# A change to a kernel

A Trainium2 kernel in Tile. Each change is traced through the code before it is run; then its result is given, and at the end why.

## The inputs

The reference program's inputs, by name, type and shape:

~~~text
x: float32 [64, 256, 256]
adj: float32 [64, 256, 256]
L0_gnn_theta: float32 [256, 256]
L0_gnn_W_h: float32 [256, 256]
L0_gnn_W_t: float32 [256, 256]
L0_gnn_b_t: float32 [256]
L0_ffn_W_ih: float32 [1024, 256]
L0_ffn_W_hh: float32 [1024, 256]
L0_ffn_b_ih: float32 [1024]
L0_ffn_b_hh: float32 [1024]
L0_ffn_W_lin: float32 [2, 256]
L0_ffn_b_lin: float32 [2]
L0_ffn_fw_att: float32 [1, 256]
L0_ffn_bw_att: float32 [1, 256]
L1_gnn_W: float32 [256, 256]
L1_gnn_b: float32 [256]
L1_ffn_Wt: float32 [1024, 256]
L1_ffn_bt: float32 [1024]
L1_ffn_sl_cvx: float32 [1024, 8]
L1_ffn_of_cvx: float32 [1024, 8]
L1_ffn_sl_ccv: float32 [1024, 8]
L1_ffn_of_ccv: float32 [1024, 8]
L1_ffn_alpha: float32 [1024]
L1_ffn_Wc: float32 [256, 1024]
L1_ffn_bc: float32 [1024]
L1_ffn_Wg: float32 [256, 1024]
L1_ffn_bg: float32 [1024]
L1_ffn_Wd: float32 [1024, 256]
L1_ffn_bd: float32 [256]
~~~

## The kernel

This version passes the check below. Parts that the changes do not touch are left out, as marked.

~~~python
import math
from contextlib import ExitStack
import concourse.bass as bass
import concourse.tile as tile
from concourse import mybir
from concourse.masks import make_identity
from concourse._compat import with_exitstack
F32 = mybir.dt.float32
F32R = mybir.dt.float32r
BF16 = mybir.dt.bfloat16
I16 = mybir.dt.int16
I32 = mybir.dt.int32
# ... lines 13 to 16 left out
PSUM = bass.MemoryType.PSUM
DRAM = bass.MemoryType.DRAM
P = 128
# ... lines 20 to 30 left out
RANKS = [rank for rank, count in RANK_COUNTS for _ in range(count)]
# ... lines 32 to 34 left out
HINGES = HRANKS[0]
BIG = 1e30
TINY = 1e-12
class Plan:
    class Op:
        def __init__(self, engine, cost, run, needs, at, takes, gives, moved):
# ... lines 41 to 43 left out
            self.ready, self.after, self.behind = 0.0, [], []
            for op in needs:
                op.after.append(self)
    def __init__(self, bufs, far, landing):
        self.bufs, self.far, self.landing = bufs, far, landing
        self.ops, self.last = [], {}
    def add(self, engine, cost, run, needs=(), at=0.0, takes=(), gives=(), moved=0.0, line=None):
        op = self.Op(engine, cost, run, needs, at, takes, gives, moved)
        if line is not None:
            if line in self.last:
                self.last[line].behind.append(op)
# ... lines 55 to 57 left out
        self.ops.append(op)
        return op
    def in_order(self):
        held, slots, until, freed = {}, {}, {}, {}
# ... lines 62 to 64 left out
        waiting = {op.engine: [] for op in self.ops}
        free = dict.fromkeys(waiting, 0.0)
        for op in self.ops:
            if op.left == 0:
                waiting[op.engine].append(op)
# ... lines 70 to 79 left out
        for _ in range(len(self.ops)):
            best = None
            for ops in waiting.values():
                for op in ops:
                    start = start_of(op)
                    if start is not None:
                        key = (start, op.at, op.nth)
                        if best is None or key < best[0]:
                            best = key, op
            (start, _, _), op = best
# ... lines 90 to 94 left out
            for key in op.takes:
                slots[key[0]].append(key)
# ... lines 97 to 104 left out
            for then in op.after + op.behind:
                then.left -= 1
                if then.left == 0:
                    waiting[then.engine].append(then)
            yield op
@with_exitstack
def kernel_body(ctx: ExitStack, tc: tile.TileContext, a: dict, out: bass.AP):
    nc = tc.nc
    B, N, D = a["x"].shape
    H = D
    K = D // P
    NC = N // P
    FF = a["Wt"].shape[0]
    NF = FF // P
    NP = a["sl_cvx"].shape[1]
    NG = 4 * H // P
    assert K == 2 and NC == 2
    const = ctx.enter_context(tc.tile_pool(name="const", bufs=1))
    dram = ctx.enter_context(tc.tile_pool(name="dram", bufs=1, space=DRAM))
    ident = const.tile([P, P], F32, name="ident")
    make_identity(nc, ident)
    ident_b = const.tile([P, P], BF16, name="ident_b")
    nc.vector.tensor_copy(ident_b, ident)
# ... lines 128 to 131 left out
    ones = const.tile([P, N], F32, name="ones")
# ... lines 133 to 135 left out
    BPB = min(8, B)
    NBLK = B // BPB
    TOK = BPB * N
    NT = B * NC
# ... lines 140 to 143 left out
    dis = const.tile([P, NT], F32, name="dis")
    NPR = 4 + 3 * HINGES
    odd = const.tile([P, NF], F32, name="odd")
    prm = const.tile([P, NF, NPR], F32, name="prm")
    num_f = const.tile([P, P], F32, name="num_f")
    with tc.tile_pool(name="num", bufs=1) as pool:
# ... lines 150 to 162 left out
    x1_d = dram.tile([B, N, D], F32, name="x1_d")
# ... lines 164 to 167 left out
    wT_d = dram.tile([D, FF], F32, name="wT_d")
    x2_d = dram.tile([B, N, D], F32, name="x2_d")
    tot_d = dram.tile([B, D], F32, name="tot_d")
    def token_rows(t):
        return t.rearrange("(c p) d -> p c d", p=P)
    def pay_rows(b, of=pay_d):
        blk, n0 = divmod(b * N, NB * P)
        return token_rows(of[blk][n0 : n0 + N, :])
# ... lines 176 to 194 left out
    def transposed(psum, x, b):
        pt = psum.tile([P, 2, 2 * P], F32, name=f"pt_{b}", tag="pt")
        for i in range(2):
            for j in range(2):
                nc.tensor.transpose(
                    pt[:, j, i * P : (i + 1) * P], x[:, i, j * P : (j + 1) * P], ident
                )
        return pt
    ew_d = dram.tile([P, NF, D + 1], BF16, name="ew_d")
    ewT_d = dram.tile([P, K, FF], BF16, name="ewT_d")
    unit_d = dram.tile([FF, 4 * D + NPR], F32, name="unit_d")
    wc_d = dram.tile([D, FF], F32, name="wc_d")
    wg_d = dram.tile([D, FF], F32, name="wg_d")
    wd_d = dram.tile([FF, D], F32, name="wd_d")
    keep_ctx = ExitStack()
    kp = keep_ctx.enter_context(tc.tile_pool(name="kp", bufs=1))
    w_max = kp.tile([P, NF], F32, name="w_max")
    w_min = kp.tile([P, NF], F32, name="w_min")
    def room_of(pool, ranks):
        bins = ranks[0] + 1
        room = pool.tile([P, bins], F32, name=f"room_{bins}")
        for i, n in enumerate(range(bins - 1, -1, -1)):
            nc.gpsimd.memset(room[:, i : i + 1], float(sum(r > n for r in ranks) * P))
        return room
    def sort(sp, psum, need, room, over, tag):
# ... lines 220 to 236 left out
        for j in cols:
            pt = psum.tile([P, 512], F32, name=f"pt_{tag}_{j.start}", tag="pc")
            pt = pt[:, : j.stop - j.start]
            nc.tensor.matmul(pt, ones_b, hot_c[:, j], start=True, stop=True)
            nc.vector.tensor_copy(tot_c[:, j], pt)
# ... lines 242 to 248 left out
        for j in cols:
            pt = psum.tile([P, 512], F32, name=f"pw_{tag}_{j.start}", tag="pc")
            pt = pt[:, : j.stop - j.start]
            nc.tensor.matmul(pt, earlier, hot_c[:, j], start=True, stop=True)
            nc.vector.tensor_tensor(pos_c[:, j], pos_c[:, j], pt, ALU.add)
        nc.vector.tensor_tensor(pos, pos, hot, ALU.mult)
        at = sp.tile([P, nb], F32, name=f"at_{tag}", tag="at")
# ... lines 256 to 264 left out
        pp = psum.tile([P, 2, nb], F32, name=f"pp_{tag}", tag="pc")
        ch = min(nb, 16)
        for i0 in range(0, nb, ch):
            some = slice(i0, i0 + ch)
            rhot = sp.tile([P, ch, P], BF16, name=f"rhot_{tag}_{i0}", tag=f"rhot{i0 // ch % 2}")
            nc.vector.tensor_tensor(
                rhot,
                row[:, some].unsqueeze(2).to_broadcast([P, ch, P]),
# ... lines 273 to 275 left out
            thot = sp.tile([P, ch, 2, nb], BF16, name=f"thot_{tag}_{i0}", tag=f"thot{i0 // ch % 2}")
            nc.vector.tensor_tensor(
                thot[:, :, 0, :],
                til[:, some].unsqueeze(2).to_broadcast([P, ch, nb]),
# ... lines 280 to 282 left out
            nc.vector.tensor_tensor(
                thot[:, :, 1, :],
                thot[:, :, 0, :],
                num_f[:, some].unsqueeze(2).to_broadcast([P, ch, nb]),
# ... lines 287 to 305 left out
    with tc.tile_pool(name="b0", bufs=1) as wp, tc.tile_pool(name="psb", bufs=1, space=PSUM) as psb:
        bias = wp.tile([6, 4 * P], F32, name="bias")
        part = wp.tile([6, 4 * P], F32, name="part")
        cols = wp.tile([P, 2, NG], F32, name="cols")
        for i, n in enumerate(("b_ih", "b_hh")):
# ... lines 311 to 315 left out
        for g in range(4):
            nc.tensor.transpose(
                pb[:, g * P : (g + 1) * P],
                thrice[:, 2 * g : 2 * g + 2, :].rearrange("p j i -> p (j i)"),
                ident,
# ... lines 321 to 327 left out
        def thirds(rows_b, b, part, nth):
            for i in range(3):
                nc.vector.tensor_copy(rows_b, b)
                if i < 2:
                    nc.vector.tensor_tensor(part, b, rows_b, ALU.subtract)
                    later = wp.tile([nth.shape[0], 1], F32, name=f"later_{i}", tag=f"later{nth.shape[0]}")
                    nc.vector.tensor_scalar(later, nth, float(i), None, ALU.is_gt)
                    nc.vector.tensor_tensor(part, part, b, ALU.subtract)
                    nc.vector.tensor_scalar(part, part, later, None, ALU.mult)
                    nc.vector.tensor_tensor(b, b, part, ALU.add)
        thirds(bias6, bias, part, nth)
        nc.vector.tensor_scalar(halves, num_f[:6, :], float(B), None, ALU.is_ge)
        nc.vector.tensor_scalar(halves, halves, second, None, ALU.is_equal)
        b_t = wp.tile([3, D], F32, name="b_t")
        nc.scalar.dma_start(b_t, a["b_t"][0].partition_broadcast(3))
        thirds(b_t3, b_t, part[:3, :D], rows[:3, 0:1])
        b_d = wp.tile([3, D], F32, name="b_d")
        nc.scalar.dma_start(b_d, a["bd"].partition_broadcast(3))
        thirds(b_d3[:, 0, :], b_d, part[:3, :D], rows[:3, 0:1])
# ... lines 347 to 352 stand in the diff
        tc.tile_pool(name="p1", bufs=2) as p1,
        tc.tile_pool(name="l1", bufs=4) as l1,
        tc.tile_pool(name="a1", bufs=3) as a1,
        tc.tile_pool(name="e1", bufs=1) as e1,
        tc.tile_pool(name="u1", bufs=2) as u1,
        tc.tile_pool(name="s1", bufs=4) as s1,
        tc.tile_pool(name="ps_t1", bufs=2, space=PSUM) as ps_t,
        tc.tile_pool(name="ps_f1", bufs=1, space=PSUM) as ps_f,
        tc.tile_pool(name="ps_m1", bufs=1, space=PSUM) as ps_m,
        tc.tile_pool(name="ps_a1", bufs=1, space=PSUM) as ps_a,
        tc.tile_pool(name="ps_d1", bufs=1, space=PSUM) as ps_d,
    ):
        w_thh = wp.tile([P, K, 2 * D], F32, name="w_thh")
# ... lines 366 to 369 left out
        class Batch0:
            def __init__(self, b):
                self.b = b
            def load(self):
                b = self.b
                self.x = l1.tile([P, NC, D], F32, name=f"x_{b}", tag="x")
                self.adjT = a1.tile([P, NC, N], F32, name=f"adjT_{b}", tag="adjT")
                nc.sync.dma_start(self.x, token_rows(a["x"][b]))
                nc.sync.dma_start(self.adjT, token_rows(a["adjT"][b]))
            def enter(self):
                b = self.b
                self.absT = p1.tile([P, NC, N], F32, name=f"absT_{b}", tag="absT")
                nc.scalar.activation(self.absT, self.adjT, AF.Abs)
                self.mom = moments(s1, self.x, b)
            def turn(self):
# ... lines 385 to 399 left out
                pt = transposed(ps_t, xn, b)
                self.xnT = p1.tile([P, K, N], F32, name=f"xnT_{b}", tag="xnT")
                nc.vector.tensor_copy(self.xnT, pt)
            def weigh(self):
                b = self.b
                def product(t, w, row=None):
                    for c in range(NC):
                        if row is not None:
                            nc.tensor.matmul(t[:, c, :], ones_b[:3, :], row, start=True, stop=False)
                        for k in range(K):
                            nc.tensor.matmul(
# ... lines 411 to 413 left out
                                start=(k == 0 and row is None),
# ... lines 415 to 425 left out
                nc.scalar.copy(self.het, pf[:, :, D:])
                pg = ps_m.tile([P, NC, D], F32, name=f"pg_{b}", tag="pg")
                product(pg, w_t, b_t3)
                self.th = e1.tile([P, NC, D], F32, name=f"th_{b}", tag="th")
                nc.scalar.activation(self.th, pg, AF.Tanh, scale=0.5)
            def spread(self):
# ... lines 432 to 447 left out
                nc.scalar.copy(rowsum[:, b * NC : (b + 1) * NC], pa[:, :, D])
                nc.vector.tensor_tensor(o, o, self.het, ALU.subtract)
                nc.vector.scalar_tensor_tensor(o, self.th, 1.0, o, ALU.add, ALU.mult)
# ... lines 451 to 456 left out
            def add(self):
                b = self.b
                x1 = self.x1 = p1.tile([P, NC, D], F32, name=f"x1_{b}", tag="x1")
                nc.vector.scalar_tensor_tensor(x1, self.e, -1.0, self.o, ALU.add, ALU.add)
                nc.sync.dma_start(token_rows(x1_d[b]), x1)
                self.mom = moments(s1, x1, f"1_{b}", "1")
            def leave(self):
                b = self.b
                xn = normalised(p1, self.x1, *self.mom, f"1_{b}")
                pt = transposed(ps_t, xn, f"1_{b}")
                nc.scalar.copy(XT[:, :, :, b], pt)
# ... lines 468 to 471 left out
        def unit_rows(f, j):
            return unit_d[f * P : (f + 1) * P, j * D : (j + 1) * D]
        def unit_tile(f):
# ... lines 475 to 478 left out
            for j, n in ((1, "Wc"), (2, "Wg")):
                w_k = u1.tile([P, K, P], F32, name=f"{n}_{f}", tag="w_k")
                nc.sync.dma_start(
                    w_k, a[n].rearrange("(k p) f -> p k f", p=P)[:, :, f * P : (f + 1) * P]
                )
                pt = ps_t.tile([P, K, P], F32, name=f"p{n}_{f}", tag="pt")
                for k in range(K):
                    nc.tensor.transpose(pt[:, k, :], w_k[:, k, :], ident)
                w_k = u1.tile([P, K, P], F32, name=f"{n}T_{f}", tag="w_k")
                nc.vector.tensor_copy(w_k, pt)
                nc.sync.dma_start(unit_rows(f, j), w_k.rearrange("p k f -> p (k f)"))
            top = u1.tile([P, 1], F32, name=f"w_top_{f}", tag="w_top")
            nc.vector.tensor_reduce(w_max[:, f : f + 1], w_f, AX.X, ALU.max)
            nc.vector.tensor_reduce(w_min[:, f : f + 1], w_f, AX.X, ALU.min)
            nc.vector.tensor_scalar(top, w_max[:, f : f + 1], -BETA, SHIFT, ALU.mult, ALU.add)
            ew_f = u1.tile([P, D + 1], BF16, name=f"ew_f{f}", tag="ew_f")
            nc.gpsimd.memset(ew_f[:, D : D + 1], 1.0)
            nc.scalar.activation(ew_f[:, :D], w_f, AF.Exp, scale=BETA, bias=top)
            nc.sync.dma_start(ew_d[:, f, :], ew_f)
            pe = ps_t.tile([P, K, P], BF16, name=f"pew_{f}", tag="pt")
            for k in range(K):
                nc.tensor.transpose(pe[:, k, :], ew_f[:, k * P : (k + 1) * P], ident_b)
            ewT_f = u1.tile([P, K, P], BF16, name=f"ewT_f{f}", tag="ewT_f")
            nc.vector.tensor_copy(ewT_f, pe)
# ... lines 503 to 508 stand in the diff
                if 0 <= i - late < B:
                    getattr(batches[i - late], piece)()
    TS = 4
    with (
        tc.tile_pool(name="w2", bufs=1) as wp,
        tc.tile_pool(name="p2", bufs=3) as p2,
        tc.tile_pool(name="y2", bufs=2) as y2,
        tc.tile_pool(name="q2", bufs=1) as q2,
        tc.tile_pool(name="q3", bufs=3) as q3,
        tc.tile_pool(name="e2", bufs=1) as ep,
        tc.tile_pool(name="ps_e2", bufs=1, space=PSUM) as ps_e,
        tc.tile_pool(name="ps_g2", bufs=1, space=PSUM) as ps_g,
        tc.tile_pool(name="ps_h2", bufs=1, space=PSUM) as ps_h,
# ... lines 522 to 536 stand in the diff
        w_lin = wp.tile([P, 2, P], F32, name="w_lin")
        lin_d = dram.tile([2, K, P], F32, name="lin_d")
        for i in range(2):
            nc.sync.dma_start(lin_d[i], a["W_lin"][:, :, i].rearrange("p k -> k p"))
        for j in range(2):
            for i in range(2):
                nc.sync.dma_start(w_lin[j * B : (j + 1) * B, i, :], lin_d[i, j].partition_broadcast(B))
        w_more = w_lin[:, 1, :]
        nc.vector.tensor_tensor(w_more, w_more, w_lin[:, 0, :], ALU.subtract)
        twin = wp.tile([P, P], F32, name="twin")
        for j in range(2):
            nc.vector.tensor_tensor(twin[:, j * B : (j + 1) * B], ident[:, :B], ident[:, B:], ALU.add)
        fw = wp.tile([P, P], F32, name="fw")
        bw = wp.tile([P, P], F32, name="bw")
        for n, t in (("fw", fw), ("bw", bw)):
            row_d = dram.tile([K, P], F32, name=f"{n}_d")
            nc.sync.dma_start(row_d, a[n].rearrange("p k -> k p"))
            for j in range(2):
                nc.sync.dma_start(t[j * B : (j + 1) * B, :], row_d[j].partition_broadcast(B))
        def gates_of(w, k, j):
            return w[:, k, :].rearrange("p (g j u) -> p j g u", g=4, j=2)[:, j]
        IFO, G, IF, O = (slice(*i) for i in ((0, 3), (3, 4), (0, 2), (2, 3)))
        bank_ifo, bank_g = (
            [ps_g.tile([P, 4, P], F32, name=f"{n}_{i}") for i in range(2)] for n in ("gates_ifo", "gates_g")
        )
        b_all = wp.tile([P, 4, P], F32, name="b_all")
        def bank(t, which):
            if which is G:
                return bank_g[t % 2][:, 0:1, :]
            return bank_ifo[t % 2][:, which, :]
        def add_to_gates(t, by, w, k, which):
            to = bank(t, which)
            for j in range(2):
                nc.tensor.matmul(
                    to[j * B : (j + 1) * B],
                    by,
                    gates_of(w, k, j)[:, which],
                    start=False,
                    stop=False,
                    tile_position=(0, j * B),
                    skip_group_check=True,
                )
        def project(t, *pieces):
            for k, which in pieces:
                add_to_gates(t, XT[:, k, t, :], w_ih, k, which)
        def steps(t, j):
            return slice(t, t + TS), slice(j * P, (j + 1) * P)
        def x1_steps(t):
            x1 = q3.tile([P, TS, P], F32, name=f"x1s_{t}", tag="x1s")
            for j in range(2):
                nt, du = steps(t, j)
                nc.sync.dma_start(x1[j * B : (j + 1) * B, :, :], x1_d[:, nt, du])
            return x1
        def over_steps(t):
            return t.unsqueeze(1).to_broadcast([P, TS, P])
        def summed(t, h, more):
            nonlocal sums
            x1 = x1_of.pop(0)
            if t + 2 * TS < N:
                x1_of.append(x1_steps(t + 2 * TS))
            yield
            pl = ps_l.tile([P, TS], F32, name=f"pl_{t}", tag="pl")
            nc.tensor.matmul(pl, twin, more, start=True, stop=True)
            was, sums = sums, y2.tile([P, TS + 1, P], F32, name=f"sums_{t}", tag="sums")
            if was is None:
                nc.vector.memset(sums[:, 0, :], 0.0)
# ... lines 603 to 609 stand in the diff
            def add_step(i):
                nc.vector.scalar_tensor_tensor(
                    pre[:, i + 1, :], h[:, i, :], g[:, i : i + 1], pre[:, i, :], ALU.mult, ALU.add
                )
            add_step(0)
            add_step(1)
# ... lines 616 to 621 stand in the diff
            nc.vector.tensor_tensor(x1, x1, w, ALU.add)
            yield
            w = q2.tile([P, TS, P], F32, name=f"wb_{t}", tag="w")
            nc.vector.tensor_tensor(w, pre[:, 1:, :], over_steps(bw), ALU.mult)
            yield
            nc.vector.tensor_tensor(x1, x1, w, ALU.subtract)
            for j in range(2):
                nt, du = steps(t, j)
                nc.sync.dma_start(x2_d[:, nt, du], x1[j * B : (j + 1) * B, :, :])
        for t in range(2):
            nc.tensor.matmul(bank(t, IF), halves, bias6[:, : 2 * P], start=True, stop=True)
            nc.tensor.matmul(
                bank(t, O), halves, bias6[:, 3 * P :], start=False, stop=True, skip_group_check=True
            )
            nc.tensor.matmul(bank(t, G), halves, bias6[:, 2 * P : 3 * P], start=True, stop=True)
# ... lines 637 to 707 stand in the diff
        nc.vector.tensor_scalar(rowsum, rowsum, 1.0, None, ALU.add)
        nc.vector.tensor_scalar(dis, rowsum, 0.0, None, ALU.is_equal)
# ... lines 710 to 716 stand in the diff
        cols = {}
        for n in ("bt", "alpha", "bc", "bg"):
            cols[n] = small(f"e_{n}", NF)
            nc.sync.dma_start(cols[n], a[n])
        z_lo, z_hi = small("z_lo", NF), small("z_hi", NF)
        for z, w, x in ((z_lo, w_min, LARGEST[0]), (z_hi, w_max, LARGEST[1])):
            V.tensor_tensor(z, w, cols["bt"], ALU.add)
            V.tensor_scalar(z, z, x, None, ALU.add)
        share = small("share", 2, NF)
        nc.scalar.activation(share[:, 0, :], cols["alpha"], AF.Sigmoid)
        V.tensor_scalar(share[:, 1, :], share[:, 0, :], -1.0, None, ALU.add)
        is_h, at_h, w_h = (small(n, NF, 2, NP) for n in ("is_h", "at_h", "w_h"))
        early = small("early", NP, NP)
# ... lines 730 to 733 left out
        HF = NF // 2
# ... lines 735 to 742 left out
        def envelope(kind, n, fs):
            def pair(name):
                return ep.tile(four, F32, name=f"{name}_{n}_{fs.start}", tag=name)
            def line(name):
                return ep.tile(wide, F32, name=f"{name}_{n}_{fs.start}", tag=name)
            def unit(name):
                return ep.tile([P, HF], F32, name=f"{name}_{n}_{fs.start}", tag=name)
# ... lines 750 to 819 left out
        prm_u = small("prm_u", NF, NPR)
# ... lines 821 to 823 left out
        for kind, n in enumerate(("cvx", "ccv")):
            for half in range(2):
                envelope(kind, n, slice(half * HF, (half + 1) * HF))
        one = small("one", NF)
# ... lines 828 to 831 left out
        num = [small(f"num_{i}", NF, NH) for i in range(2)]
        cur = is_h
        for i, step in enumerate((1, 2, 4, 8)):
# ... lines 835 to 840 left out
        order = sort(ep, ps_e, cur[:, :, NH - 1], room_of(ep, HRANKS), one[:, 0:1], "u")
        V.tensor_tensor(odd[:, 0:1], odd[:, 0:1], one[:, 0:1], ALU.add)
        order_i = ep.tile([P, NF], I32, name="order_i")
        V.tensor_copy(order_i, order)
        V.tensor_tensor(cur, cur, is_h, ALU.mult)
        sel, tmp = small("sel", NF, NH), small("tmp_h", NF, NH)
        for k in range(HINGES):
            sc, of, sg = (prm_u[:, :, 4 + 3 * k + n] for n in range(3))
            V.tensor_scalar(sel, cur, float(k + 1), None, ALU.is_equal)
            V.tensor_tensor(tmp, sel, w_h, ALU.mult)
            V.tensor_reduce(sc, tmp, AX.X, ALU.add)
            V.tensor_tensor(tmp, sel, at_h, ALU.mult)
            V.tensor_reduce(of, tmp, AX.X, ALU.add)
            V.tensor_scalar(sg, sc, 0.0, None, ALU.is_ge)
            V.tensor_scalar(sg, sg, 2.0, -1.0, ALU.mult, ALU.add)
            V.tensor_tensor(sc, sc, sg, ALU.mult)
            V.tensor_tensor(of, cols["bt"], of, ALU.subtract)
            V.tensor_tensor(of, of, sc, ALU.mult)
# ... lines 859 to 881 stand in the diff
        tc.tile_pool(name="w3", bufs=1) as wp,
        ExitStack() as ctx3,
    ):
        w_g = wp.tile([P, K, D], F32, name="w_g")
        b_g = wp.tile([P, D], F32, name="b_g")
        ew = wp.tile([P, NF, D + 1], BF16, name="ew")
        ewT = wp.tile([P, K, FF], BF16, name="ewT")
        nc.sync.dma_start(ew, ew_d)
        nc.sync.dma_start(ewT, ewT_d)
        nc.sync.dma_start(w_g, a["W"].rearrange("(k p) e -> p k e", p=P))
        nc.sync.dma_start(b_g, a["b"].partition_broadcast(P))
        bufs3 = {
            "x2": 6, "adjT": 6, "tot": 4, "xnT": 3, "hs": 3, "xn": 4, "xc": 4, "ex": 3, "exT": 3, "rT": 3, "xm": 3,
            "pt": 2, "mm": 2, "pc": 4,
        }
        pools3 = {
            n: ctx3.enter_context(
                tc.tile_pool(name=f"{n}3", bufs=k, **({"space": PSUM} if n in ("pt", "mm", "pc") else {}))
# ... lines 900 to 902 left out
        p3 = ctx3.enter_context(tc.tile_pool(name="p3", bufs=10))
# ... lines 904 to 906 left out
        def new3(key, shape, dtype=F32):
            name = "_".join(str(i) for i in key)
            made[key] = pools3[key[0]].tile(shape, dtype, name=f"l3_{name}", tag=key[0])
            return made[key]
        def pieces(b):
            dis_b = dis[:, b * NC : (b + 1) * NC]
# ... lines 913 to 916 left out
            def few(n, *shape):
                small[n] = p3.tile([P, *shape], F32, name=f"{n}_{b}", tag=n)
# ... lines 919 to 939 left out
            def offset():
# ... lines 941 to 962 left out
            def diagonal():
                for c in range(NC):
                    diag = got("adjT")[:, c, c * P : (c + 1) * P]
                    nc.gpsimd.tensor_tensor(diag, diag, ident, ALU.add)
            def turn():
                pt, xn = new3(("pt", b), [P, K, N]), made["xn", b, 1]
                for c in range(NC):
                    for k in range(K):
                        nc.tensor.transpose(pt[:, k, c * P : (c + 1) * P], xn[:, c, k * P : (k + 1) * P], ident)
            def keep():
                nc.scalar.copy(new3(("xnT", b), [P, K, N]), got("pt"))
            def by_weight():
                ph = new3(("mm", b, 1), [P, NC, D])
                for c in range(NC):
                    for k in range(K):
                        nc.tensor.matmul(
                            ph[:, c, :],
# ... lines 980 to 1033 left out
            def turn_powers():
                pe = new3(("pc", b, "e"), [P, K, N], BF16)
# ... lines 1036 to 1040 left out
            def keep_powers():
                nc.scalar.copy(new3(("exT", b), [P, K, N], BF16), made["pc", b, "e"])
            def totals(f0):
                def run():
                    pz = new3(("pc", b, f0), [P, 2, N])
# ... lines 1046 to 1055 left out
            def inverse(f0):
                def run():
                    rT = new3(("rT", b), [P, NF, N], BF16) if f0 == 0 else got("rT")
                    nc.scalar.activation(
                        rT[:, f0 : f0 + 2, :].bitcast(I16),
                        made["pc", b, f0].bitcast(I32),
# ... lines 1062 to 1066 left out
            def shares(c):
                def run():
                    pu = new3(("pc", b, "u", c), [P, D + 1])
                    for f in range(NF):
                        nc.tensor.matmul(
                            pu,
# ... lines 1073 to 1075 left out
                            stop=(f == NF - 1),
                        )
                return run
            def choose(c):
                def run():
                    i, xc, pu = b * NC + c, got("xc"), made["pc", b, "u", c]
                    xm = new3(("xm", b), [P, NC, D]) if c == 0 else got("xm")
                    left = few(f"left{c}", 1)
                    nc.vector.scalar_tensor_tensor(
                        xm[:, c, :], pu[:, :D], EVEN, xc[:, c, :], ALU.mult, ALU.is_ge, accum_out=left
                    )
                    nc.vector.reciprocal(left, left)
                    nc.vector.scalar_tensor_tensor(
                        xm[:, c, :], xc[:, c, :], left, pu[:, :D], ALU.mult, ALU.is_gt,
                        accum_out=need[:, i : i + 1],
                    )
                return run
            def keep_sum(c):
                i = b * NC + c
                return lambda: nc.scalar.copy(zinv[:, i : i + 1], made["pc", b, "u", c][:, D : D + 1])
# ... lines 1096 to 1098 left out
            PE, DVE, ACT, POOL, SP = "PE", "DVE", "ACT", "POOL", "SP"
# ... lines 1100 to 1106 left out
            t = put(
                SP, 0.6, load("tot", [P, D], lambda: tot_d[b].partition_broadcast(P)), (), ["tot"], at=early, moved=0.4
            )
            adj = put(
                SP, 0.6, load("adjT", [P, NC, N], lambda: token_rows(a["adjT"][b])), (), ["adjT"], at=early, moved=0.7
            )
            x = put(DVE, 0.68, add_tot, [x, t], gives=["tot"])
            x = put(DVE, 0.85, spread(2), [x])
            x = put(POOL, 1.3, lambda: (scale(2)(), offset()), [x])
            n1 = put(ACT, 0.84, by_line, [x], [("xn", b, 1)])
            more = put(POOL, 1.27, add_b, [n1])
            adj = put(POOL, 0.9, diagonal, [adj])
            x = put(PE, 0.62, turn, [n1], ["pt"], [("xn", b, 1)])
            x = put(ACT, 0.56, keep, [x], ["xnT"], ["pt"])
            x = put(PE, 1.87, by_weight, [x], [("mm", b, 1)], ["xnT"])
            x = put(ACT, 0.78, weigh, [x], ["hs"], [("mm", b, 1)])
            x = put(PE, 1.87, by_adj, [x, adj], [("mm", b, 2)], ["hs", "adjT"])
            x2 = put(DVE, 0.82, enter, [x, more], gives=[("mm", b, 2)])
            x = put(DVE, 0.85, spread(3), [x2])
            x = put(POOL, 0.95, scale(3), [x])
            n2 = put(DVE, 0.72, normal(3, ("xn", b)), [x], ["xn"], ["x2"])
# ... lines 1128 to 1130 left out
            x = put(DVE, 0.65, tops, [n2])
            lim = put(POOL, 0.6, limits, [x])
            x = put(DVE, 0.58, bound, [lim], ["xc"])
            x = put(ACT, 1.84, powers, [x], ["ex"])
            powered = x
            x = put(PE, 0.5, turn_powers, [x], [("pc", b, "e")], ["ex"])
            ex = put(ACT, 0.54, keep_powers, [x], ["exT"], [("pc", b, "e")])
            done = []
            for f0 in range(0, NF, 2):
                x = put(PE, 0.48, totals(f0), [ex], [("pc", b, f0)], ["exT"])
                done.append(put(ACT, 0.5, inverse(f0), [x] + done[-1:], ["rT"] if f0 == 0 else [], [("pc", b, f0)]))
            picked = []
            for c in range(NC):
                x = put(PE, 0.98, shares(c), done, [("pc", b, "u", c)], ["rT"])
                picked.append(
                    put(
                        DVE, 1.1, choose(c), [x, powered] + picked, ["xm"] if c == 0 else [],
                        [("pc", b, "u", c), "xc"],
                    )
                )
                put(ACT, 0.2, keep_sum(c), [x], gives=[("pc", b, "u", c)])
            x = put(DVE, 0.7, mask, picked, gives=["xn"])
            put(SP, 0.6, store("xm", lambda: pay_rows(b)[:, :, D : 2 * D]), [x], gives=["xm"], moved=0.7)
        for b in range(B):
            pieces(b)
        ENG = mybir.EngineType
        with tc.manual_schedule(engines={ENG.PE, ENG.DVE, ENG.Activation, ENG.Pool, ENG.SP}):
# ... lines 1158 to 1160 left out
    CH = 512
    BPC = CH // N
    NCH = TOK // CH
    class FeedForward:
        def __init__(self, wp, units_sorted):
            self.w_c = wp.tile([P, K, FF], F32, name="w_c")
            self.w_gt = wp.tile([P, K, FF], F32, name="w_gt")
            self.w_d = wp.tile([P, NF, D], F32, name="w_d")
            wc, wg, wd = (wc_d, wg_d, wd_d) if units_sorted else (a["Wc"], a["Wg"], a["Wd"])
# ... lines 1170 to 1175 left out
            if units_sorted:
                col["bc"], col["bg"] = prm[:, :, 2], prm[:, :, 3]
                return
            for n in ("bt", "alpha", "bc", "bg"):
                col[n] = wp.tile([P, NF], F32, name=f"col_{n}")
                nc.scalar.dma_start(col[n], a[n])
            lines = self.lines = {}
            for n in ("sl_cvx", "of_cvx", "sl_ccv", "of_ccv"):
                lines[n] = wp.tile([P, NF, NP], F32, name=f"lines_{n}")
                nc.scalar.dma_start(lines[n], a[n].rearrange("(t p) j -> p t j", p=P))
            self.s_a = wp.tile([P, NF], F32, name="s_a")
            self.s_b = wp.tile([P, NF], F32, name="s_b")
            nc.scalar.activation(self.s_a, col["alpha"], AF.Sigmoid)
# ... lines 1189 to 1191 left out
        def classical(self, xr, tag):
            both = []
            for n, wgt, bias, func in (
                ("cl", self.w_c, self.col["bc"], AF.Gelu),
                ("gg", self.w_gt, self.col["bg"], AF.Sigmoid),
            ):
                res = self.cgp.tile([P, NF, CH], F32, name=f"{n}_{tag}", tag=n)
                for f in range(NF):
                    pc = self.ps_c.tile([P, CH], F32, name=f"pc_{n}_{tag}_{f}", tag="pc")
                    for k in range(K):
                        nc.tensor.matmul(
                            pc,
# ... lines 1204 to 1208 left out
                    nc.scalar.activation(res[:, f, :], pc, func, bias=bias[:, f : f + 1])
                both.append(res)
            return both
        def fused(self, f, t, cl, gg, out, tag):
            ends = []
            for n, op in (("cvx", ALU.max), ("ccv", ALU.min)):
                end = self.p4.tile([P, CH], F32, name=f"{n}_{tag}_{f}", tag=n)
                for j in range(NP):
                    u = end
                    if j:
                        u = self.u4.tile([P, CH], F32, name=f"u_{n}_{tag}_{f}_{j}", tag="u")
# ... lines 1220 to 1228 left out
                ends.append(end)
# ... lines 1230 to 1237 left out
        def down(self, fused, res, tag):
            po = self.ps_o.tile([P, NC, D], F32, name=f"po_{tag}", tag="po")
            for c in range(NC):
                nc.tensor.matmul(po[:, c, :], ones[0:1, :P], self.b_d, start=True, stop=False)
                for f in range(NF):
                    nc.tensor.matmul(
# ... lines 1244 to 1247 left out
                        stop=(f == NF - 1),
                    )
                nc.vector.tensor_tensor(res[c], res[c], po[:, c, :], ALU.add)
    with ExitStack() as ctx4:
        wp = ctx4.enter_context(tc.tile_pool(name="w4", bufs=1))
# ... lines 1253 to 1256 left out
        with (
            tc.tile_pool(name="s4", bufs=1) as sp,
            tc.tile_pool(name="ps_s4", bufs=2, space=PSUM) as ps_s,
# ... lines 1260 to 1270 left out
        nc.vector.tensor_scalar(minus, ident, -1.0, None, ALU.mult)
        bufs = {
            "pay": 5, "xr": 3, "tk": 12, "row": 14, "acc": 8, "cl": 4, "gg": 4, "u": 4, "fu": 12, "sum": 3,
            "pc": 2, "pa": 1, "pv": 2, "po": 1, "top": 1,
        }
        pools = {
            n: ctx4.enter_context(
                tc.tile_pool(name=f"{n}4", bufs=k, **({"space": PSUM} if n in ("pc", "pa", "pv", "po", "top") else {}))
# ... lines 1279 to 1282 left out
        def place(i, of):
            j = i % NB
            return bass.IndirectOffsetOnAxis(ap=perm[i // NB][:, of, j : j + 1], axis=0)
        GT = CH // P
        NGR = NT // GT
        mixed = [[] for _ in range(NGR)]
        for j in range(NT):
            least = min((m for m in mixed if len(m) < GT), key=lambda m: sum(RANKS[k] for k in m))
            least.append(j)
        UNITS = [f for pair in zip(range(NF), range(NF - 1, -1, -1)) for f in pair][:NF]
        AHEAD = 0.4
        PE, DVE, ACT, POOL = "PE", "DVE", "ACT", "POOL"
        plan = Plan(bufs, far=0.4, landing=3.5)
        tiles = {}
        def new(key, shape, dtype=F32):
            name = "_".join(map(str, key))
            tiles[key] = pools[key[0]].tile(shape, dtype, name=name, tag=key[0])
            return tiles[key]
        def fetch_pay(g, q, i):
            def run():
                pay = new(("pay", g, q), [P, 2, D])
                nc.gpsimd.indirect_dma_start(
# ... lines 1305 to 1307 left out
        def pick(g, q, r, step):
            def run():
                xm = tiles["pay", g, q][:, 1, :]
                if r == 0 and step == 0:
                    tk = pools["tk"]
                    tiles["val", g, q] = tk.tile([P, BINS], F32, name=f"val_{g}_{q}", tag="val")
                    tiles["num", g, q] = tk.tile([P, BINS], U32, name=f"num_{g}_{q}", tag="num")
# ... lines 1315 to 1322 left out
        def turn_x(g, q):
            def run():
                if q == 0:
                    new(("xr", g), [P, K, CH])
                pt = new(("pc", g, q), [P, K, P])
# ... lines 1328 to 1357 left out
        def classical(g, f, n):
            wgt = ff.w_c if n == "cl" else ff.w_gt
            def run():
                pc = new(("pc", g, n, f), [P, CH])
# ... lines 1362 to 1374 left out
                    tiles["pc", g, n, f],
# ... lines 1376 to 1397 left out
        def hinge(g, f, k):
            sc, of, _ = (prm[:, f, 4 + 3 * k + n : 5 + 3 * k + n] for n in range(3))
# ... lines 1400 to 1402 left out
        def add_hinge(g, f, k):
            def run():
                pv, sg = tiles["pv", g, f], prm[:, f, 6 + 3 * k : 7 + 3 * k]
                nc.vector.scalar_tensor_tensor(pv, tiles["u", g, f, k], sg, pv, ALU.mult, ALU.add)
            return run
        def gate(g, f):
# ... lines 1409 to 1411 left out
        def more(g, f):
# ... lines 1413 to 1447 left out
        for g in range(NGR):
            n_all = max(1, sum(RANKS[i] - 1 for i in mixed[g]))
            done, kept, ends = 0, [], []
            for q, i in enumerate(mixed[g]):
# ... lines 1452 to 1466 left out
                pc, xr = ("pc", g, q), ("xr", g)
# ... lines 1468 to 1491 left out
            for part in range(NF // 2):
                kinds = ("gg", "cl") if part % 2 else ("cl", "gg")
                for j, (n, f) in enumerate((n, f) for n in kinds for f in UNITS[2 * part : 2 * part + 2]):
                    at, pc = g + 0.7 + part / 4 + j / 16, ("pc", g, n, f)
# ... lines 1496 to 1526 left out
        ENG = mybir.EngineType
        with tc.manual_schedule(engines={ENG.PE, ENG.DVE, ENG.Activation, ENG.Pool}):
# ... lines 1529 to 1545 left out
    with tc.If(bad > 0):
        with (
            tc.tile_pool(name="w5", bufs=1) as wp,
            tc.tile_pool(name="acc5", bufs=1) as accp,
            tc.tile_pool(name="xb5", bufs=3) as xbp,
            tc.tile_pool(name="p5", bufs=2) as p4,
            tc.tile_pool(name="u5", bufs=3) as u4,
            tc.tile_pool(name="cg5", bufs=1) as cgp,
            tc.tile_pool(name="ps_c5", bufs=4, space=PSUM) as ps_c,
            tc.tile_pool(name="ps_o5", bufs=3, space=PSUM) as ps_o,
        ):
# ... lines 1557 to 1564 left out
            with tc.For_i(0, NBLK, 1) as blk:
                acc = [accp.tile([P, TOK], F32, name=f"accg{f}", tag=f"acc{f}") for f in range(NF)]
                for j in range(BPB):
# ... lines 1568 to 1571 left out
                    pt = ps_c.tile([P, K, N], F32, name=f"ptg_{j}", tag="pc")
# ... lines 1573 to 1670 left out
~~~

## The check

Each version is built for the chip and then run in the instruction-level simulator with its race detector on. The run must end, and the outputs must be finite and agree with the reference within bounds. A version can fail by a data race, a semaphore race, a deadlock, NaN or inf, wrong values, a read of memory that it has not written, or a refusal by the build. The simulator fills memory that was never written with NaN and refuses most reads of bytes that still belong to an earlier tile. Tile gives a tile its slot at its first write; tiles of one tag take their slots in the order in which the code first writes them, while other ready work may be reordered; a deadlock over slots is found when the kernel is built.

## Change 1, to the kernel above

~~~diff
--- before.py
+++ after.py
@@ -347,6 +347,13 @@
         nc.vector.tensor_copy(b_d3[:, 1, :], b_d3[:, 0, :])
     xt_ctx = ExitStack()
     xt_pool = xt_ctx.enter_context(tc.tile_pool(name="xt", bufs=1))
+    w_ih = xt_pool.tile([P, K, 4 * H], F32, name="w_ih")
+    def load_gates(w, n):
+        for j, gate in enumerate((0, 1, 3, 2)):
+            nc.sync.dma_start(
+                w[:, :, j * H : (j + 1) * H],
+                a[n].rearrange("(k p) g -> p k g", p=P)[:, :, gate * H : (gate + 1) * H],
+            )
     XT = xt_pool.tile([P, K, N, B], F32, name="XT")
     with (
         tc.tile_pool(name="w1", bufs=1) as wp,
@@ -503,6 +510,8 @@
             nc.sync.dma_start(ewT_d[:, :, f * P : (f + 1) * P], ewT_f)
         batches = [Batch0(b) for b in range(B)]
         for i in range(B + 4):
+            if i == B // 2:
+                load_gates(w_ih, "W_ihT")
             if 4 <= i < 4 + NF:
                 unit_tile(i - 4)
             for piece, late in order:
@@ -522,15 +531,8 @@
         tc.tile_pool(name="ps_l2", bufs=1, space=PSUM) as ps_l,
     ):
         assert 2 * B == P and H == D
-        w_ih = wp.tile([P, K, 4 * H], F32, name="w_ih")
         w_hh = wp.tile([P, K, 4 * H], F32, name="w_hh")
-        GATES = (0, 1, 3, 2)
-        for w, n in ((w_ih, "W_ihT"), (w_hh, "W_hhT")):
-            for i, gate in enumerate(GATES):
-                nc.sync.dma_start(
-                    w[:, :, i * H : (i + 1) * H],
-                    a[n].rearrange("(k p) g -> p k g", p=P)[:, :, gate * H : (gate + 1) * H],
-                )
+        load_gates(w_hh, "W_hhT")
         b_lin = wp.tile([P, 2], F32, name="b_lin")
         nc.sync.dma_start(b_lin, a["b_lin"].partition_broadcast(P))
         nc.vector.tensor_tensor(b_lin[:, 0:1], b_lin[:, 1:2], b_lin[:, 0:1], ALU.subtract)
@@ -603,7 +605,10 @@
             else:
                 nc.scalar.copy(sums[:, 0, :], was[:, TS, :])
             pre = sums
-            nc.vector.scalar_tensor_tensor(x1, h, 2.0, x1, ALU.mult, ALU.add)
+            def add_h():
+                nc.vector.scalar_tensor_tensor(x1, h, 2.0, x1, ALU.mult, ALU.add)
+            if t + TS < N:
+                add_h()
             yield
             g = y2.tile([P, TS], F32, name=f"g_{t}", tag="g")
             nc.vector.tensor_scalar(g, pl, b_lin[:, 0:1], 0.0, ALU.add, ALU.is_gt)
@@ -616,6 +621,9 @@
             yield
             add_step(2)
             add_step(3)
+            if t + TS == N:
+                yield
+                add_h()
             w = q2.tile([P, TS, P], F32, name=f"wf_{t}", tag="w")
             nc.vector.tensor_tensor(w, pre[:, :TS, :], over_steps(fw), ALU.mult)
             yield
@@ -637,71 +645,8 @@
         nc.scalar.copy(b_all[:, IFO, :], bank(0, IFO))
         nc.scalar.copy(b_all[:, G, :], bank(0, G))
         project(0, *((k, which) for k in range(K) for which in (IFO, G)))
-        c_prev = hT = h_buf = h_was = more_was = sums = None
-        parts = []
-        x1_of = [x1_steps(0), x1_steps(TS)]
-        ENG = mybir.EngineType
-        def gate_of(h, more, i):
-            junk = q2.tile([P, P], F32, name=f"junk_{t}_{i}", tag="junk")
-            nc.vector.scalar_tensor_tensor(
-                junk, h[:, i, :], 1.0, w_more, ALU.mult, ALU.mult, accum_out=more[:, i : i + 1]
-            )
-        with tc.manual_schedule(engines={ENG.PE, ENG.Activation, ENG.DVE}):
-            for t in range(N):
-                def recur(which):
-                    for k in range(K if t else 0):
-                        add_to_gates(t, hT[:, k, :], w_hh, k, which)
-                sg = p2.tile([P, 2, P], F32, name=f"sg_{t}", tag="sg")
-                gt = p2.tile([P, P], F32, name=f"gt_{t}", tag="gt")
-                so = p2.tile([P, P], F32, name=f"so_{t}", tag="so")
-                cc = p2.tile([P, P], F32, name=f"cc_{t}", tag="cc")
-                th = p2.tile([P, P], F32, name=f"th_{t}", tag="th")
-                recur(IF)
-                nc.scalar.activation(sg, bank(t, IF), AF.Sigmoid)
-                recur(G)
-                nc.scalar.activation(gt, bank(t, G)[:, 0, :], AF.Tanh)
-                if t + 1 < N:
-                    project(t + 1, (0, G))
-                recur(O)
-                nc.scalar.activation(so, bank(t, O)[:, 0, :], AF.Sigmoid)
-                if t + 1 < N:
-                    project(t + 1, (0, IFO), (1, IF))
-                if t == 0:
-                    nc.vector.tensor_tensor(cc, sg[:, 0, :], gt, ALU.mult)
-                else:
-                    nc.vector.tensor_tensor(cc, sg[:, 1, :], c_prev, ALU.mult)
-                    nc.vector.tensor_tensor(gt, sg[:, 0, :], gt, ALU.mult)
-                    nc.vector.tensor_tensor(cc, cc, gt, ALU.add)
-                nc.scalar.activation(th, cc, AF.Tanh)
-                if t > 0:
-                    gate_of(h_buf, more, (t - 1) % TS)
-                if t % TS == 0:
-                    h_was, more_was = h_buf, more if t else None
-                    h_buf = p2.tile([P, TS, P], F32, name=f"h_{t}", tag="h")
-                    more = y2.tile([P, TS], F32, name=f"more_{t}", tag="more")
-                    if t:
-                        parts.append(summed(t - TS, h_was, more_was))
-                h = h_buf[:, t % TS, :]
-                nc.vector.tensor_tensor(h, so, th, ALU.mult)
-                ph = ps_h.tile([P, K, B], F32, name=f"ph2_{t}", tag="ph2")
-                nc.tensor.transpose(ph.rearrange("p k b -> p (k b)"), h, ident)
-                if t + 1 < N:
-                    project(t + 1, (1, G), (1, O))
-                hT = p2.tile([P, K, B], F32, name=f"hT_{t}", tag="hT")
-                nc.vector.tensor_copy(hT, ph)
-                if t + 2 < N:
-                    nc.scalar.copy(bank(t, IFO), b_all[:, IFO, :])
-                    nc.scalar.copy(bank(t, G), b_all[:, G, :])
-                parts = [part for part in parts if next(part, part) is not part]
-                c_prev = cc
-            gate_of(h_buf, more, TS - 1)
-            parts.append(summed(N - TS, h_buf, more))
-            while parts:
-                parts = [part for part in parts if next(part, part) is not part]
-        total = wp.tile([P, P], F32, name="total")
-        nc.vector.tensor_tensor(total, sums[:, TS, :], bw, ALU.mult)
-        for j in range(2):
-            nc.sync.dma_start(tot_d[:, j * P : (j + 1) * P], total[j * B : (j + 1) * B, :])
+        behind = ExitStack()
+        behind.enter_context(tc.high_priority(offset=-(10**6)))
         some = wp.tile([P, NT], F32, name="some")
         mhalves = wp.tile([P, NT], F32, name="mhalves")
         nc.gpsimd.memset(mhalves, -0.5)
@@ -710,7 +655,6 @@
         nc.vector.tensor_scalar(some, dis, -1.0, 1.0, ALU.mult, ALU.add)
         nc.vector.tensor_tensor(dis, dis, rowsum, ALU.add)
         nc.gpsimd.tensor_tensor(dis, dis, mhalves, ALU.pow)
-        nc.vector.tensor_tensor(dis, dis, some, ALU.mult)
         V = nc.vector
         def small(name, *shape):
             return ep.tile([P, *shape], F32, name=name)
@@ -859,23 +803,109 @@
         for k, n in enumerate(("bc", "bg")):
             V.tensor_copy(prm_u[:, :, 2 + k], cols[n])
         nc.sync.dma_start(unit_d.rearrange("(t p) e -> p t e", p=P)[:, :, 4 * D :], prm_u)
-        for f in range(NF):
-            rows_f = ep.tile([P, 4 * D + NPR], F32, name=f"rows_f{f}", tag="rows_f")
-            nc.gpsimd.indirect_dma_start(
-                rows_f, None, unit_d, bass.IndirectOffsetOnAxis(ap=order_i[:, f : f + 1], axis=0)
-            )
-            V.tensor_copy(prm[:, f, :], rows_f[:, 4 * D :])
-            nc.sync.dma_start(wd_d[f * P : (f + 1) * P, :], rows_f[:, 3 * D : 4 * D])
-            for j, t_d in enumerate((wT_d, wc_d, wg_d)):
-                pt = ps_e.tile([P, K, P], F32, name=f"pu_{f}_{j}", tag="pc")
-                for k in range(K):
-                    c0 = j * D + k * P
-                    nc.tensor.transpose(pt[:, k, :], rows_f[:, c0 : c0 + P], ident)
-                w_k = ep.tile([P, K, P], F32, name=f"w_k{f}_{j}", tag="d")
-                V.tensor_copy(w_k, pt)
-                nc.sync.dma_start(
-                    t_d.rearrange("(k p) f -> p k f", p=P)[:, :, f * P : (f + 1) * P], w_k
+        behind.close()
+        def over_the_steps():
+            for _ in range(16):
+                yield
+            nc.vector.tensor_tensor(dis, dis, some, ALU.mult)
+            for _ in range(48):
+                yield
+            for f in range(NF):
+                rows_f = ep.tile([P, 4 * D + NPR], F32, name=f"rows_f{f}", tag="rows_f")
+                nc.gpsimd.indirect_dma_start(
+                    rows_f, None, unit_d, bass.IndirectOffsetOnAxis(ap=order_i[:, f : f + 1], axis=0)
                 )
+                for _ in range(4):
+                    yield
+                V.tensor_copy(prm[:, f, :], rows_f[:, 4 * D :])
+                nc.sync.dma_start(wd_d[f * P : (f + 1) * P, :], rows_f[:, 3 * D : 4 * D])
+                yield
+                for j, t_d in enumerate((wT_d, wc_d, wg_d)):
+                    pt = ps_e.tile([P, K, P], F32, name=f"pu_{f}_{j}", tag="pc")
+                    for k in range(K):
+                        c0 = j * D + k * P
+                        nc.tensor.transpose(pt[:, k, :], rows_f[:, c0 : c0 + P], ident)
+                        yield
+                    w_k = ep.tile([P, K, P], F32, name=f"w_k{f}_{j}", tag="d")
+                    V.tensor_copy(w_k, pt)
+                    nc.sync.dma_start(
+                        t_d.rearrange("(k p) f -> p k f", p=P)[:, :, f * P : (f + 1) * P], w_k
+                    )
+                    yield
+        c_prev = hT = h_buf = h_was = more_was = sums = None
+        parts, aside = [], over_the_steps()
+        x1_of = [x1_steps(0), x1_steps(TS)]
+        ENG = mybir.EngineType
+        def gate_of(h, more, i):
+            junk = q2.tile([P, P], F32, name=f"junk_{t}_{i}", tag="junk")
+            nc.vector.scalar_tensor_tensor(
+                junk, h[:, i, :], 1.0, w_more, ALU.mult, ALU.mult, accum_out=more[:, i : i + 1]
+            )
+        with tc.manual_schedule(engines={ENG.PE, ENG.Activation, ENG.DVE}):
+            for t in range(N):
+                def recur(which):
+                    for k in range(K if t else 0):
+                        add_to_gates(t, hT[:, k, :], w_hh, k, which)
+                sg = p2.tile([P, 2, P], F32, name=f"sg_{t}", tag="sg")
+                gt = p2.tile([P, P], F32, name=f"gt_{t}", tag="gt")
+                so = p2.tile([P, P], F32, name=f"so_{t}", tag="so")
+                cc = p2.tile([P, P], F32, name=f"cc_{t}", tag="cc")
+                th = p2.tile([P, P], F32, name=f"th_{t}", tag="th")
+                recur(IF)
+                nc.scalar.activation(sg, bank(t, IF), AF.Sigmoid)
+                recur(G)
+                nc.scalar.activation(gt, bank(t, G)[:, 0, :], AF.Tanh)
+                if t + 1 < N:
+                    project(t + 1, (0, G))
+                recur(O)
+                nc.scalar.activation(so, bank(t, O)[:, 0, :], AF.Sigmoid)
+                if t + 1 < N:
+                    project(t + 1, (0, IFO), (1, IF))
+                if t == 0:
+                    nc.vector.tensor_tensor(cc, sg[:, 0, :], gt, ALU.mult)
+                else:
+                    nc.vector.tensor_tensor(cc, sg[:, 1, :], c_prev, ALU.mult)
+                    nc.vector.tensor_tensor(gt, sg[:, 0, :], gt, ALU.mult)
+                    nc.vector.tensor_tensor(cc, cc, gt, ALU.add)
+                nc.scalar.activation(th, cc, AF.Tanh)
+                if t > 0:
+                    gate_of(h_buf, more, (t - 1) % TS)
+                if t % TS == 0:
+                    h_was, more_was = h_buf, more if t else None
+                    h_buf = p2.tile([P, TS, P], F32, name=f"h_{t}", tag="h")
+                    more = y2.tile([P, TS], F32, name=f"more_{t}", tag="more")
+                    if t:
+                        parts.append(summed(t - TS, h_was, more_was))
+                h = h_buf[:, t % TS, :]
+                nc.vector.tensor_tensor(h, so, th, ALU.mult)
+                next(aside, None)
+                ph = ps_h.tile([P, K, B], F32, name=f"ph2_{t}", tag="ph2")
+                nc.tensor.transpose(ph.rearrange("p k b -> p (k b)"), h, ident)
+                if t + 1 < N:
+                    project(t + 1, (1, G), (1, O))
+                hT = p2.tile([P, K, B], F32, name=f"hT_{t}", tag="hT")
+                nc.vector.tensor_copy(hT, ph)
+                if t + 2 < N:
+                    nc.scalar.copy(bank(t, IFO), b_all[:, IFO, :])
+                    nc.scalar.copy(bank(t, G), b_all[:, G, :])
+                parts = [part for part in parts if next(part, part) is not part]
+                c_prev = cc
+            for _ in aside:
+                pass
+            gate_of(h_buf, more, TS - 1)
+            final = summed(N - TS, h_buf, more)
+            next(final)
+            next(final)
+            parts = [part for part in parts if next(part, part) is not part]
+            next(final)
+            next(final)
+            total = wp.tile([P, P], F32, name="total")
+            nc.vector.tensor_tensor(total, sums[:, TS, :], bw, ALU.mult)
+            for j in range(2):
+                nc.sync.dma_start(tot_d[:, j * P : (j + 1) * P], total[j * B : (j + 1) * B, :])
+            parts.append(final)
+            while parts:
+                parts = [part for part in parts if next(part, part) is not part]
     xt_ctx.close()
     keep_ctx.close()
     with (
~~~

### Trace

1. The hunks in order.
   - a. `w_ih` moves from pool `w2` to `xt` (bufs=1), and `load_gates` is defined.
   - b. `load_gates(w_ih, "W_ihT")` is issued in the batch loop at `i == B // 2`.
   - c. Phase 2 loads only `w_hh`, through `load_gates`.
   - d. `summed` gains `add_h`. For the last group (`t + TS == N`) it runs after `add_step(3)` and one extra `yield`.
   - e. The LSTM loop leaves its place. `behind` sets a low priority on the envelope and sort code, which now comes first.
   - f. The `dis`/`some` product moves into `over_the_steps`.
   - g. The unit gather (`rows_f`, `pu_*` in `ps_e` tag "pc", `w_k` tag "d", `prm`, `wd_d`, `wT_d`, `wc_d`, `wg_d`) becomes the generator `over_the_steps`, stepped once per `t` inside `manual_schedule`.
   - h. The tail steps `final` four times by hand, advances `parts` once, computes `total`, and then drains `parts + [final]`.

2. Hunks a to c. `assert 2 * B == P` gives B = 64, and `assert K == 2 and NC == 2` gives D = H = N = 256. `w_ih` is 2·1024·4 = 8192 bytes per partition. Phase 2 gives up the same 8 KiB in `w2`, so only phase 1 grows. XT is 2·256·64·4 = 128 KiB. The remaining phase-1 tiles are partly left out, so the total cannot be formed. The gate order (0, 1, 3, 2) and the slices `j * H` are as before. `w_ih` is written at i = 32, and its first read is `project(0, ...)` in phase 2 under the same name. The DMA targets are disjoint quarters. This closes.

3. Hunks e and f. Does the moved envelope need an LSTM result? Its printed inputs include `w_min` and `w_max` (phase 1), `cols` from DRAM, `num_f`, `ones_b`, `earlier`, and `rowsum` (phase 1). `total`, `sums` and `h_buf` do not appear in it. `dis` is finished by `nc.vector.tensor_tensor(dis, dis, some, ALU.mult)` after 16 trips, and its printed reader is `dis_b` in phase 3. `some` lies in `wp`, which stays open. Printed top-level names such as `order`, `step`, `sg`, `w`, `x` and `cols` do not replace any name that the LSTM closures read (`steps`, `w_more`, `bw`, `fw`, `twin`, `bank`). `sums` is set to None before any `summed` runs. This closes for the printed lines.

4. Hunk g. `order_i` and `prm_u` are produced before the loop. Per f there are 4 + 1 + 3·(2 + 1) = 14 yields, after 16 + 48 = 64. Whatever NF is, `for _ in aside: pass` drains the rest. Could the interleaving hold a slot across itself? For each j: transposes for k = 0 and 1, then `V.tensor_copy(w_k, pt)` reads `pt`, and only then is the next `pu` written. `w_k` (tag "d") is released by a DMA on SP, which is not in the manual set. `rows_f` is released by `wd_d` and the last transposes, all written before the next gather. The gather is on Pool, also outside the set. PSUM tags and pools are the same ones as before. The indirect DMA targets SBUF, and PE writes only PSUM. No cycle here.

5. Hunk d, in the steady loop. The yields of `summed` for an ordinary group are:
   - #1 after the x1 load;
   - #2 after `pl`, `sums` and `add_h`;
   - #3 after `add_step(1)`;
   - #4 after `add_step(3)` and the write of `wf`;
   - #5 after `x1 + w`;
   - #6 after the write of `wb`;
   - #7 runs `x1 - w` and ends.

   `wf` and `wb` are both `q2.tile(..., tag="w")`, and `q2` has bufs=1, so there is one slot. The group made at trip t0 reaches #1 at t0, #4 at t0+3, #6 at t0+5 and #7 at t0+6. The next group, made at t0+4, writes its `wf` at t0+7. Written order is wf, read, wb, read, then the next wf. First trips: the group for 0 is made at t = 4, writes wf_0 at 7 and wb_0 at 9, and reads wb_0 at 10; wf_4 comes at 11. One slot suffices.

6. The tail, with numbers. `summed(248)` is made at t = 252 and takes #1 to #4 at t = 252, 253, 254 and 255. It therefore leaves the loop with wf_248 written and unread. Group 244 was made at 248, ended at 254, and is gone from `parts`.
   - `next(final)` twice: the x1 pop, then `pl_252`, sums_252 and the copy from `was[:, TS, :]`. That source was written by group 248's #4. Good.
   - `parts` once: group 248 takes #5, reading wf_248. The slot is free.
   - `next(final)` to #3: steps 0 and 1.
   - `next(final)`: steps 2 and 3, then the new `yield` before `add_h`.
   - `total` reads `sums[:, TS, :]`, which is complete.
   - `sums` has two slots. sums_252 takes that of sums_244, whose last reads (wb_244 and then group 248's copy from `was[:, TS, :]`) were at t = 253. Good.

7. Now `parts.append(final)`, so `parts` = [group 248 at #5, final at the new yield]. First pass of `while parts`: group 248 goes first and runs to #6, writing wb_248 into the only "w" slot. Its read, `nc.vector.tensor_tensor(x1, x1, w, ALU.subtract)`, belongs to #7. In the same pass `final` resumes with `add_h()` and then `w = q2.tile([P, TS, P], F32, name=f"wf_{t}", tag="w")` and its multiply. The second pass brings group 248's #7, which reads wb_248.

   Is wb_248 still held when wf_252 is first written? Its only reader is written later, so yes. Written order on DVE: write wb_248, add_h, write wf_252, read wb_248.

8. Can the reader overtake? Both instructions are `nc.vector`, and this drain now stands inside `with tc.manual_schedule(engines={ENG.PE, ENG.Activation, ENG.DVE})`, as the indentation of the `while` shows. Taking the name at its word, DVE keeps the written order there. The write of wf_252 waits for the release of wb_248; that release waits for a DVE instruction queued behind it. That is a cycle on one engine, and nothing on another engine can break it. The check states that a tile gets its slot at its first write and that a slot deadlock is found at build.

9. Is this pairing new? In the old tail `summed(252)` was appended unstarted. Pass 1 was 248 #5 and 252 #1; pass 2 was #6 and #2; pass 3 was #7 (reading wb_248) and #3; pass 4 wrote wf_252. The read came one pass before the write. Stepping `final` four times ahead while group 248 moves once removes that spacing. The added yield falls one short of putting the read first again.

10. Other tags in the tail. `x1s` has 3 slots for two live tiles. `g` and `more` have 2 slots each and are written in group order. `junk` is only written, by DVE. `total` is a fresh tile in `wp`. `add_h` reads h_252 in `p2`, whose tag "h" gets no later tile. These close.

11. Weighing. The steady loop, the moved envelope, the gather generator and the early `w_ih` load show no fault in the printed lines. The tail puts the first write of wf_252 ahead of the last read of wb_248 in the one-slot tag "w", both on the ordered DVE. That holds on every schedule and needs no timing. The forecast is a slot deadlock reported when the kernel is built. The remaining doubt is how strictly `manual_schedule` binds DVE.

Verdict before the run: it deadlocks (chance of passing: 5 in 100).

### Result

The version deadlocked.

~~~text
DeadlockException: Deadlock detected!
Tile wf_252_19572 (needed by I-19573, InstTensorTensor from kernel.py::628) is waiting for a slot of tag 'w' of pool 'q2' (bufs=1); all of that tag's slots are held by wb_248_19569.
If the tiles on a line above must be live at the same time, raise bufs= for their tag or give some of them another tag.
  line 1697, in kernel: with tile.TileContext(nc) as tc:
~~~

## Trying a fix

Steps 7 to 9 found this: `wf_252_19572`, needed by I-19573 at line 628, waits for the one slot of tag `w` in `q2`, held by `wb_248_19569`. As long as both tiles share the one slot, the repair must put group 248's last read first; one more `yield` after the late `add_h()` does so without delaying `total`.

~~~diff
--- before.py
+++ after.py
@@ -625,4 +625,5 @@
                 yield
                 add_h()
+                yield
             w = q2.tile([P, TS, P], F32, name=f"wf_{t}", tag="w")
             nc.vector.tensor_tensor(w, pre[:, :TS, :], over_steps(fw), ALU.mult)
~~~

The first drain pass writes wb_248 and runs `add_h()`; in the second, group 248 reads wb_248 before `final` writes wf_252. From there the last group alone alternates write and read in the slot, and earlier groups keep their spacing. No tile is added by the patch. The remaining risk is a fault that the deadlock hid, such as an order between the moved envelope and the loop. Chance of passing: 85 in 100.

The patched version passed the check.

The passing run confirms that the slot deadlock is gone and that this change hid no second fault from the check; the patched version was not run on a chip. The patch cures the fault and adds only the order that one slot needs. The early `total` and the rest of the change stay. One more pass over `parts` before `parts.append(final)` would be another place to mend it.

## Why change 1 failed

The rule comes from the stated check: a tile takes its slot at its first write, and tiles of one tag are first written in code order. So, in a tag with one slot, a tile's last read has to come before the next tile's first write where both stand on one ordered queue. Before the change, the unstarted `summed(N - TS, h_buf, more)` joined `parts` with three steps to take before the one that writes its `wf`, and the older group finished within those three.

On a chip. The build stops while the instructions are being ordered, so no program exists and nothing reaches a chip.

The trace in hindsight. Steps 7 and 8 decided it: the message names the same tile pair and the same slot, though no queue. Step 9's count of the old tail holds, and its remark that the added `yield` falls one short is borne out by the patched version. Step 8 took `manual_schedule` at its name; the result is consistent with that reading, though no printed line states it. Its "this drain now stands inside" marks no difference, since the drain stood inside the same `with` before the change. Step 2 could not form the phase-1 space total, because lines are left out; the patched version keeps `w_ih` in `xt`, and its build passed. It also keeps the interleaved gather with tags "pc" and "d", so its pass agrees with step 4.

To carry over. When generators that share a one-slot tag are stepped by hand, list their writes and reads in emitted order and check that each tile's last read comes before the next tile's first write on that queue, above all in the drain after the loop.
